# Moving the clamped key-sum preparation of the attention normaliser from the vector engine to GpSimd

A Trainium2 kernel in raw Bass, reviewed for correctness before it was run.

## The reference

~~~python
import numpy as np
import jax
import jax.numpy as jnp
def _softmax(x, axis=-1):
    return jax.nn.softmax(x, axis=axis)
def _gelu(x):
    return jax.nn.gelu(x, approximate=True)
def _silu(x):
    return jax.nn.silu(x)
def _sigmoid(x):
    return jax.nn.sigmoid(x)
def _layernorm(x, axis=-1, eps=1e-05):
    m = jnp.mean(x, axis=axis, keepdims=True)
    v = jnp.var(x, axis=axis, keepdims=True)
    return (x - m) / jnp.sqrt(v + eps)
def _scatter_add(tgt, idx, src, axis=0):
    return tgt.at[idx].add(src)
def _segment_sum(src, seg, n):
    return jax.ops.segment_sum(src, seg, n)
kernel_name = 'mk_adaln_d1_jaxref_r8_21106e'
def setup_inputs(seed: int=0):
    np.random.seed(seed)
    _w = jnp.asarray
    def _L0_attn_setup():
        import jax, jax.numpy as jnp
        import numpy as np
        N, L, D, A, F, B = (4, 512, 128, 128, 512, 8)
        EPS_LN = 1e-06
        EPS_Z = 1e-06
        def _layernorm(x, scale, bias):
            m = jnp.mean(x, axis=-1, keepdims=True)
            v = jnp.mean(jnp.square(x - m), axis=-1, keepdims=True)
            return (x - m) * jax.lax.rsqrt(v + EPS_LN) * scale + bias
        def _block(x, p):
            Wq, bq, Wk, bk, Wv, bv, Wo, bo, ln1_s, ln1_b, Wf1, bf1, Wf2, bf2, ln2_s, ln2_b = p
            residual = x
            q = jnp.einsum('nld,da->nla', x, Wq) + bq
            k = jnp.einsum('nld,da->nla', x, Wk) + bk
            v = jnp.einsum('nld,da->nla', x, Wv) + bv
            Q = jax.nn.elu(q) + 1.0
            K = jax.nn.elu(k) + 1.0
            KV = jnp.einsum('nsh,nsh->nh', K, v)
            Ksum = jnp.sum(K, axis=1)
            Z = 1.0 / (Q * Ksum[:, None, :] + EPS_Z)
            V = Q * KV[:, None, :] * Z
            attn = jax.nn.gelu(jnp.einsum('nla,ad->nld', V, Wo) + bo)
            x = _layernorm(attn + residual, ln1_s, ln1_b)
            residual = x
            h = jax.nn.gelu(jnp.einsum('nld,df->nlf', x, Wf1) + bf1)
            ff = jax.nn.gelu(jnp.einsum('nlf,fd->nld', h, Wf2) + bf2)
            x = _layernorm(ff + residual, ln2_s, ln2_b)
            return (x, None)
        key = jax.random.key(seed)
        ks = jax.random.split(key, 10)
        s = 0.02
        x = jax.random.normal(ks[0], (N, L, D), dtype=jnp.float32)
        Wq = jax.random.normal(ks[1], (B, D, A), dtype=jnp.float32) * s
        Wk = jax.random.normal(ks[2], (B, D, A), dtype=jnp.float32) * s
        Wv = jax.random.normal(ks[3], (B, D, A), dtype=jnp.float32) * s
        Wo = jax.random.normal(ks[4], (B, A, D), dtype=jnp.float32) * s
        Wf1 = jax.random.normal(ks[5], (B, D, F), dtype=jnp.float32) * s
        Wf2 = jax.random.normal(ks[6], (B, F, D), dtype=jnp.float32) * s
        return {'x': x, 'Wq': Wq, 'bq': jnp.zeros((B, A), jnp.float32), 'Wk': Wk, 'bk': jnp.zeros((B, A), jnp.float32), 'Wv': Wv, 'bv': jnp.zeros((B, A), jnp.float32), 'Wo': Wo, 'bo': jnp.zeros((B, D), jnp.float32), 'ln1_s': jnp.ones((B, D), jnp.float32), 'ln1_b': jnp.zeros((B, D), jnp.float32), 'Wf1': Wf1, 'bf1': jnp.zeros((B, F), jnp.float32), 'Wf2': Wf2, 'bf2': jnp.zeros((B, D), jnp.float32), 'ln2_s': jnp.ones((B, D), jnp.float32), 'ln2_b': jnp.zeros((B, D), jnp.float32)}
    _L0_attn_in = _L0_attn_setup()
    def _L0_ffn_setup():
        import jax, jax.numpy as jnp
        import numpy as np
        TOP_K = 2
        key = jax.random.key(seed)
        ks = jax.random.split(key, 8)
        B, S, H, F, E = (1, 128, 128, 128, 8)
        Fs = 2 * F
        s = lambda k, shape, scale: jax.random.normal(k, shape, dtype=jnp.float32) * scale
        return {'x': s(ks[0], (B, S, H), 1.0), 'router_w': s(ks[1], (H, E), 0.02), 'gate_w': s(ks[2], (E, H, F), 0.02), 'up_w': s(ks[3], (E, H, F), 0.02), 'down_w': s(ks[4], (E, F, H), 0.02), 'shared_gate_w': s(ks[5], (H, Fs), 0.02), 'shared_up_w': s(ks[6], (H, Fs), 0.02), 'shared_down_w': s(ks[7], (Fs, H), 0.02)}
    _L0_ffn_in = _L0_ffn_setup()
    _L0_c = _w((lambda *s: np.random.randn(*s).astype(np.float32) * 0.05)(8, 128))
    _L0_wmod = _w((lambda *s: np.random.randn(*s).astype(np.float32) * 0.05)(128, 6 * 128) * 128 ** (-0.5))
    _d = {'L0_attn_x': _L0_attn_in['x'], 'L0_attn_Wq': _L0_attn_in['Wq'], 'L0_attn_bq': _L0_attn_in['bq'], 'L0_attn_Wk': _L0_attn_in['Wk'], 'L0_attn_bk': _L0_attn_in['bk'], 'L0_attn_Wv': _L0_attn_in['Wv'], 'L0_attn_bv': _L0_attn_in['bv'], 'L0_attn_Wo': _L0_attn_in['Wo'], 'L0_attn_bo': _L0_attn_in['bo'], 'L0_attn_ln1_s': _L0_attn_in['ln1_s'], 'L0_attn_ln1_b': _L0_attn_in['ln1_b'], 'L0_attn_Wf1': _L0_attn_in['Wf1'], 'L0_attn_bf1': _L0_attn_in['bf1'], 'L0_attn_Wf2': _L0_attn_in['Wf2'], 'L0_attn_bf2': _L0_attn_in['bf2'], 'L0_attn_ln2_s': _L0_attn_in['ln2_s'], 'L0_attn_ln2_b': _L0_attn_in['ln2_b'], 'L0_ffn_router_w': _L0_ffn_in['router_w'], 'L0_ffn_gate_w': _L0_ffn_in['gate_w'], 'L0_ffn_up_w': _L0_ffn_in['up_w'], 'L0_ffn_down_w': _L0_ffn_in['down_w'], 'L0_ffn_shared_gate_w': _L0_ffn_in['shared_gate_w'], 'L0_ffn_shared_up_w': _L0_ffn_in['shared_up_w'], 'L0_ffn_shared_down_w': _L0_ffn_in['shared_down_w'], 'L0_c': _L0_c, 'L0_wmod': _L0_wmod}
    _x0 = _d['L0_attn_x']
    _d['L0_attn_x'] = jax.random.normal(jax.random.fold_in(jax.random.key(seed), 1), (8, 256, 128), dtype=_x0.dtype)
    del _x0
    return _d
def reference(L0_attn_x, L0_attn_Wq, L0_attn_bq, L0_attn_Wk, L0_attn_bk, L0_attn_Wv, L0_attn_bv, L0_attn_Wo, L0_attn_bo, L0_attn_ln1_s, L0_attn_ln1_b, L0_attn_Wf1, L0_attn_bf1, L0_attn_Wf2, L0_attn_bf2, L0_attn_ln2_s, L0_attn_ln2_b, L0_ffn_router_w, L0_ffn_gate_w, L0_ffn_up_w, L0_ffn_down_w, L0_ffn_shared_gate_w, L0_ffn_shared_up_w, L0_ffn_shared_down_w, L0_c, L0_wmod):
    def _L0_attn_ref(x, Wq, bq, Wk, bk, Wv, bv, Wo, bo, ln1_s, ln1_b, Wf1, bf1, Wf2, bf2, ln2_s, ln2_b):
        import jax, jax.numpy as jnp
        import numpy as np
        N, L, D, A, F, B = (4, 512, 128, 128, 512, 8)
        EPS_LN = 1e-06
        EPS_Z = 1e-06
        def _layernorm(x, scale, bias):
            m = jnp.mean(x, axis=-1, keepdims=True)
            v = jnp.mean(jnp.square(x - m), axis=-1, keepdims=True)
            return (x - m) * jax.lax.rsqrt(v + EPS_LN) * scale + bias
        def _block(x, p):
            Wq, bq, Wk, bk, Wv, bv, Wo, bo, ln1_s, ln1_b, Wf1, bf1, Wf2, bf2, ln2_s, ln2_b = p
            residual = x
            q = jnp.einsum('nld,da->nla', x, Wq) + bq
            k = jnp.einsum('nld,da->nla', x, Wk) + bk
            v = jnp.einsum('nld,da->nla', x, Wv) + bv
            Q = jax.nn.elu(q) + 1.0
            K = jax.nn.elu(k) + 1.0
            KV = jnp.einsum('nsh,nsh->nh', K, v)
            Ksum = jnp.sum(K, axis=1)
            Z = 1.0 / (Q * Ksum[:, None, :] + EPS_Z)
            V = Q * KV[:, None, :] * Z
            attn = jax.nn.gelu(jnp.einsum('nla,ad->nld', V, Wo) + bo)
            x = _layernorm(attn + residual, ln1_s, ln1_b)
            residual = x
            h = jax.nn.gelu(jnp.einsum('nld,df->nlf', x, Wf1) + bf1)
            ff = jax.nn.gelu(jnp.einsum('nlf,fd->nld', h, Wf2) + bf2)
            x = _layernorm(ff + residual, ln2_s, ln2_b)
            return (x, None)
        params = (Wq, bq, Wk, bk, Wv, bv, Wo, bo, ln1_s, ln1_b, Wf1, bf1, Wf2, bf2, ln2_s, ln2_b)
        out, _ = jax.lax.scan(_block, x, params)
        return out
    def _L0_ffn_ref(x, router_w, gate_w, up_w, down_w, shared_gate_w, shared_up_w, shared_down_w):
        import jax, jax.numpy as jnp
        import numpy as np
        TOP_K = 2
        B, S, H = x.shape
        N = B * S
        xf = x.reshape(N, H)
        scores = jax.nn.softmax(xf @ router_w, axis=-1)
        topk_scores, topk_idx = jax.lax.top_k(scores, TOP_K)
        E = scores.shape[-1]
        combine = jnp.zeros((N, E), dtype=x.dtype).at[jnp.arange(N)[:, None], topk_idx].add(topk_scores)
        g = jnp.einsum('nh,ehf->enf', xf, gate_w)
        u = jnp.einsum('nh,ehf->enf', xf, up_w)
        y = jnp.einsum('enf,efh->enh', jax.nn.silu(g) * u, down_w)
        routed = jnp.einsum('enh,ne->nh', y, combine)
        shared = jax.nn.silu(xf @ shared_gate_w) * (xf @ shared_up_w) @ shared_down_w
        return (shared + routed).reshape(B, S, H)
    x = L0_attn_x
    mod = (_silu(L0_c) @ L0_wmod).reshape(L0_c.shape[0], 6, 1, -1)
    sa, ca, ga, sb, cb, gb = (mod[:, 0], mod[:, 1], mod[:, 2], mod[:, 3], mod[:, 4], mod[:, 5])
    ga = (2 * (ga >= 0) - 1) * jnp.maximum(jnp.abs(ga), 0.25)
    gb = (2 * (gb >= 0) - 1) * jnp.maximum(jnp.abs(gb), 0.25)
    h = _layernorm(x, axis=-1) * (1 + ca) + sa
    x = x + ga * _L0_attn_ref(h, L0_attn_Wq, L0_attn_bq, L0_attn_Wk, L0_attn_bk, L0_attn_Wv, L0_attn_bv, L0_attn_Wo, L0_attn_bo, L0_attn_ln1_s, L0_attn_ln1_b, L0_attn_Wf1, L0_attn_bf1, L0_attn_Wf2, L0_attn_bf2, L0_attn_ln2_s, L0_attn_ln2_b)
    h = _layernorm(x, axis=-1) * (1 + cb) + sb
    x = x + gb * _L0_ffn_ref(h, L0_ffn_router_w, L0_ffn_gate_w, L0_ffn_up_w, L0_ffn_down_w, L0_ffn_shared_gate_w, L0_ffn_shared_up_w, L0_ffn_shared_down_w)
    return x
_drawn_inputs = setup_inputs
def setup_inputs(seed=0):
    import zlib
    import numpy as np
    out = dict(_drawn_inputs(seed))
    spreads = {'L0_attn_bq': (0.0, 2.0),
     'L0_attn_bk': (0.0, 0.8),
     'L0_attn_bv': (0.0, 0.8),
     'L0_attn_bo': (0.0, 0.1),
     'L0_attn_ln1_s': (1.0, 0.2),
     'L0_attn_ln1_b': (0.0, 0.1),
     'L0_attn_bf1': (0.0, 0.8),
     'L0_attn_bf2': (0.0, 0.1),
     'L0_attn_ln2_s': (1.0, 0.2),
     'L0_attn_ln2_b': (0.0, 0.1)}
    factors = {'L0_attn_Wq': 64.0,
     'L0_attn_Wk': 8.0,
     'L0_attn_Wv': 8.0,
     'L0_attn_Wo': 6.46,
     'L0_attn_Wf1': 2.947,
     'L0_ffn_router_w': 8.0,
     'L0_ffn_gate_w': 8.0,
     'L0_ffn_up_w': 8.0,
     'L0_ffn_down_w': 8.0,
     'L0_ffn_shared_gate_w': 8.0,
     'L0_ffn_shared_up_w': 8.0,
     'L0_ffn_shared_down_w': 8.0}
    for name, (base, spread) in spreads.items():
        noise = np.random.default_rng([zlib.crc32(name.encode()), seed]).standard_normal(out[name].shape)
        drawn = base * np.exp(spread * noise) if base else spread * noise
        out[name] = jnp.asarray(drawn.astype(out[name].dtype))
    for name, factor in factors.items():
        out[name] = (out[name] * factor).astype(out[name].dtype)
    return out
~~~

## The kernel before

This version passed the check below.

Parts that the change does not touch are left out, as marked.

~~~python
import math
from contextlib import ExitStack
import concourse.bass as bass
from concourse import mybir
ALU = mybir.AluOpType
ACT = mybir.ActivationFunctionType
F32 = mybir.dt.float32
F32R = mybir.dt.float32r
BF16 = mybir.dt.bfloat16
AX_X = mybir.AxisListType.X
P = 128
NB, L, D = 8, 256, 128
LAYERS, F = 8, 512
E = 8
G = 512
CH = NB * L // G
HB = G // L
T = G // P
FJ = F // P
NI = LAYERS * CH
SHARED = 2
U = SHARED + E
EPS_LN, EPS_Z, EPS_MOD = 1e-6, 1e-6, 1e-5
LN_SET = "natural_log_exp_and_others"
def adaln_block(nc, x, w_qkv, w_o, w_f1, w_f2, v_a, v_bo, v_ln1, v_bf1, v_bf2, v_ln2, c_t, w_mod,
                w_router, w_unit, ident_in, select_in, lower_in, out):
    with ExitStack() as ctx:
        def sb(name, shape, dt=F32):
            return ctx.enter_context(nc.sbuf_tensor(name, shape, dt))
        def sem(name):
            return ctx.enter_context(nc.semaphore(name))
        ident = sb("ident", [P, P])
        wqkv = sb("wqkv", [P, 3 * P])
        wo = sb("wo", [P, P])
        wf1 = sb("wf1", [P, F])
        wf2 = sb("wf2", [P, FJ, P])
        va = sb("va", [P, 3])
        vbo = sb("vbo", [P, 1])
        vln1 = sb("vln1", [P, 2])
        vbf1 = sb("vbf1", [P, FJ])
        vbf2 = sb("vbf2", [P, 1])
        vln2 = sb("vln2", [P, 2])
        x0 = sb("x0", [P, CH, T, D])
        xs = [sb(f"xs{c}", [P, G]) for c in range(CH)]
        x2 = [sb(f"x2_{c}", [P, G]) for c in range(CH)]
        vt = [sb(f"vt{c}", [P, G]) for c in range(CH)]
        ek, eq = sb("ek", [P, G]), sb("eq", [P, G])
        mk, mq = sb("mk", [P, G]), sb("mq", [P, G])
        kk, qk, kv_full = sb("kk", [P, G]), sb("qk", [P, G]), sb("kv_full", [P, G])
        lden, dd = sb("lden", [P, G]), sb("dd", [P, G])
        bk1, elu_q_sb, kpos = sb("bk1", [P, 1]), sb("elu_q_sb", [P, G]), sb("kpos", [P, HB])
        ksum, kvsum, rk = sb("ksum", [P, HB]), sb("kvsum", [P, HB]), sb("rk", [P, HB])
        nck = sb("nck", [P, HB])
        g1, y1, g2, y2 = sb("g1", [P, G]), sb("y1", [P, G]), sb("g2", [P, G]), sb("y2", [P, G])
        hid = sb("hid", [P, FJ, G])
        xh = {k: sb(f"xh{k}", [P, T, D]) for k in "BDF"}
        rows = ["I0", "I1", "I2", "I3", "B", "D", "F0", "F1"]
        st = {k: sb(f"st{k}", [P, T, 6]) for k in rows}
        dif, sq, dif2, mean = ({k: sb(f"{name}{k}", [P, T]) for k in rows}
                                   for name in ("dif", "sq", "dif2", "mean"))
        ve = {k: sb(f"ve{k}", [P, T]) for k in rows}
        rs = {k: sb(f"rs{k}", [P, T]) for k in rows}
        c_eps, c_lneps, c_half = sb("c_eps", [P, 1]), sb("c_lneps", [P, 1]), sb("c_half", [P, T])
        ct, sct = sb("ct", [P, NB]), sb("sct", [P, NB])
        wmod = sb("wmod", [P, 6 * D])
        mod = sb("mod", [P, 6, NB])
        m1 = sb("m1", [P, 2, NB])
        gt = sb("gt", [P, 2, NB])
        gsg, gab = sb("gsg", [P, 2, NB]), sb("gab", [P, 2, NB])
        wr = sb("wr", [P, E])
        wu = sb("wu", [P, U, 3, P])
        wu_hi, wu_lo = sb("wu_hi", [P, U, 3, P], F32R), sb("wu_lo", [P, U, 3, P], F32R)
        h_hi = [sb(f"h_hi{i}", [P, G], F32R) for i in range(2)]
        h_lo = [sb(f"h_lo{i}", [P, G], F32R) for i in range(2)]
        sel32, sel = sb("sel32", [3 * E, E * P]), sb("sel", [3 * E, E * P], BF16)
        lower = sb("lower", [P, E * E])
        zf = sb("zf", [P, G])
        hf = [sb(f"hf{c}", [P, G]) for c in range(CH)]
        mx, lg, ex = sb("mx", [P, T]), sb("lg", [P, T, E]), sb("ex", [P, T, E])
        sm, rsm = sb("sm", [P, T]), sb("rsm", [P, T])
        cmp_gt, cmp_eq = sb("cmp_gt", [P, T, E * E]), sb("cmp_eq", [P, T, E * E])
        cmp_lo, cmp_all = sb("cmp_lo", [P, T, E * E]), sb("cmp_all", [P, T, E * E])
        rank, comb, comb2 = sb("rank", [P, T, E]), sb("comb", [P, T, E]), sb("comb2", [P, T, E])
        res1, res2 = sb("res1", [P, T, E]), sb("res2", [P, T, E])
        cs = sb("cs", [P, T, 3, E], BF16)
        identb = sb("identb", [P, P], BF16)
        cst = [sb(f"cst{c}", [3 * E, G], BF16) for c in range(CH)]
        sg = [sb(f"sg{i}", [P, G]) for i in range(2)]
        su = [sb(f"su{i}", [P, G]) for i in range(2)]
        sc = [sb(f"sc{i}", [P, G]) for i in range(3)]
        sc_hi = [sb(f"sc_hi{i}", [P, G], F32R) for i in range(2)]
        sc_lo = [sb(f"sc_lo{i}", [P, G], F32R) for i in range(2)]
        yf = sb("yf", [P, G])
        ot = [sb(f"ot{i}", [P, T, D]) for i in range(2)]
        bank = [ctx.enter_context(nc.psum_tensor(f"bank{i}", [P, G], F32)) for i in range(8)]
        ps_k, ps_q, ps_v, ps_f0, ps_f1, ps_b, ps_d, ps_y = bank
        ps_ff = [ps_f0, ps_f1, ps_y, ps_k]
        gate_bank, up_bank = [ps_k, ps_f1], [ps_b, ps_f0]
        def gates(i):
            return gate_bank[i % 2] if i else ps_v
        ld = {k: sem(f"ld_{k}") for k in ("const", "mod", "moe", "wqkv", "va", "wo", "vbo", "vln1",
                                          "wf1", "vbf1", "wf2", "vbf2", "vln2")}
        ld["x0"] = [sem(f"ld_x0_{c}") for c in range(CH)]
        consts_set = sem("consts_set")
        silu_c, mod_mm, mod_copied, mod_done = sem("silu_c"), sem("mod_mm"), sem("mod_copied"), sem("mod_done")
        ga_parts = sem("ga_parts")
        k_mm, q_mm, v_mm = sem("k_mm"), sem("q_mm"), sem("v_mm")
        ek_ready, eq_ready = sem("ek_ready"), sem("eq_ready")
        bk1_ready, elu_q, kpos_ready = sem("bk1_ready"), sem("elu_q"), sem("kpos_ready")
        mk_ready, k_ready, mq_ready, q_ready = sem("mk_ready"), sem("k_ready"), sem("mq_ready"), sem("q_ready")
        rk_ready, kv_ready, nck_ready = sem("rk_ready"), sem("kv_ready"), sem("nck_ready")
        lden_ready, dd_ready, v_ready = sem("lden_ready"), sem("dd_ready"), sem("v_ready")
# ... lines 113 to 134 left out
        stored = [sem(f"stored{i}") for i in range(2)]
        x_rows = x.rearrange("(c h p j) d -> p c h j d", c=CH, h=HB, p=P)
        out_rows = out.rearrange("(c h p j) d -> p c h j d", c=CH, h=HB, p=P)
        def buf(k, n):
            return f"F{n % 2}" if k == "F" else f"I{n}" if k == "I" else k
# ... lines 140 to 148 left out
        def routed(i):
            return i // U * E + max(i % U - SHARED, 0)
        def run(extra, place):
            if extra and place in extra:
                extra[place]()
        def splits(i):
            return min(max(i - U, 0), CH * U - U - 2)
        def unit_done(eng, i):
            if i % U >= SHARED:
                eng.wait_ge(sc_ready, routed(i) + 1)
            else:
                eng.wait_ge(su_ready, i + 1)
        def slots(eng, one_slot, extra=None):
            one_slot(0, 0, 0, extra)
            for s in range(1, CH - 1):
# ... lines 164 to 171 left out
        def _(sp):
            for c in range(CH):
                x0_rows = x0[:, c, :, :].rearrange("p (h j) d -> p h j d", h=HB)
                sp.dma_start(x0_rows, x_rows[:, c]).then_inc(ld["x0"][c], 16)
                if c == 0:
                    sp.dma_start(ident[:], ident_in).then_inc(ld["const"], 16)
            def layer_loads(l, first):
                if not first:
                    sp.wait_ge(v_mm, CH * l)
                    sp.dma_start(wqkv[:], w_qkv[l]).then_inc(ld["wqkv"], 16)
                    sp.wait_ge(kv_ready, CH * l)
                    sp.wait_ge(elu_q, CH * l)
                    sp.wait_ge(bk1_ready, l)
                    sp.dma_start(va[:], v_a[l]).then_inc(ld["va"], 16)
# ... lines 186 to 191 left out
                if not first:
                    sp.wait_ge(x2_ready, HB * CH * l)
                sp.dma_start(vln1[:], v_ln1[l]).then_inc(ld["vln1"], 16)
                if not first:
# ... lines 196 to 217 left out
            for c in range(CH):
                sp.wait_ge(ot_ready, c + 1)
                ot_rows = ot[c % 2][:, :, :].rearrange("p (h j) d -> p h j d", h=HB)
                sp.dma_start(out_rows[:, c], ot_rows).then_inc(stored[c % 2], 16)
            for i in range(2):
                sp.wait_ge(stored[i], 16 * CH // 2)
        MOE_LOADS = 16 * (3 + U)
        @block.tensor
        def _(pe):
# ... lines 227 to 244 left out
            first_to_fm(0)
            def slot(s, c, l, extra=None):
                a, b, f, d = s, s - 1, s - 2, s - 3
                if has(a):
# ... lines 249 to 253 left out
                    elif has(a - 1):
                        pe.wait_ge(k_ready, a)
                    nc.tensor.matmul(ps_k[:], wqkv[:, 0:P], xs[c][:], start=True, stop=True).then_inc(k_mm, 1)
                    if has(a - 1):
                        pe.wait_ge(elu_q, a)
                    nc.tensor.matmul(ps_q[:], wqkv[:, P:2 * P], xs[c][:], start=True, stop=True).then_inc(q_mm, 1)
                    if has(a - 1):
# ... lines 261 to 275 left out
                def ff1(j):
# ... lines 277 to 282 left out
                    if j == 3:
                        pe.wait_ge(k_ready, a + 1 if has(a) else NI)
                        if not has(a):
                            pe.wait_ge(h_ready, 4 * f)
                    if j == 0:
                        for h in range(HB):
                            pe.wait_ge(x2_ready, HB * f + h + 1)
                            mm = nc.tensor.matmul(half(ps_ff[0], h), wf1[:, 0:P], half(x2[(c - 2) % CH], h),
                                                  start=True, stop=True)
# ... lines 292 to 306 left out
                if has(b):
                    pe.wait_ge(v_ready, b + 1)
                    if (c - 1) % CH == 0:
                        pe.wait_ge(ld["wo"], 4 * b + 16)
                    wait(pe, x2_ready, HB * b)
                    if isinstance(b, int) and b == 0:
                        pe.wait_ge(x_ready, CH)
# ... lines 314 to 334 left out
            def zf_to_tm(c):
                pe.wait_ge(zf_ready, c + 1)
                if c == 0:
                    pe.wait_ge(elu_q, NI)
                if c:
                    pe.wait_ge(lg_ready, c)
# ... lines 341 to 402 left out
            def up(i):
                c, u = divmod(i, U)
                if i == 0:
                    pe.wait_ge(x2_ready, HB * NI)
                if i == 1:
                    pe.wait_ge(g2_ready, NI)
# ... lines 409 to 411 left out
            def down(i):
                c, u = divmod(i, U)
                if u == 0 and c:
                    pe.wait_ge(yf_ready, HB * c)
                if i == 0:
                    pe.wait_ge(h_ready, FJ * NI)
# ... lines 418 to 439 left out
            def result_to_tm(c):
                pe.wait_ge(yf_ready, HB * (c + 1))
                pe.wait_ge(lg_ready, min(c + 2, CH))
                pe.wait_ge(x_new, min(c + 3, CH))
# ... lines 444 to 454 left out
            slot(NI + 1, 1, LAYERS, {"start": scores_0, "before ff2": unit_0})
            for i in range(CH * U):
                c, u = divmod(i, U)
                n = c + 1
                if u == 3 and n < CH:
                    zf_to_tm(n)
                if i == U + 2:
                    last_to_tm()
                if i:
                    gate(i)
                    up(i)
                    if u == 1:
                        weights_to_fm(c)
                    if i == U + 4:
                        last_to_fm()
                    if u == 6 and n < CH:
                        norm_to_fm(n)
                    if u == 7 and n < CH:
                        scores(n)
                    if i > 1:
                        down(i - 2)
                if u >= SHARED:
                    broadcast(i)
                if u == 4 and c:
                    result_to_tm(c - 1)
            down(CH * U - 2)
            down(CH * U - 1)
            result_to_tm(CH - 1)
        @block.scalar
        def _(act):
            act.dma_start(ct[:], c_t).then_inc(ld["mod"], 16)
            act.dma_start(wmod[:], w_mod).then_inc(ld["mod"], 16)
            act.dma_start(wqkv[:], w_qkv[0]).then_inc(ld["wqkv"], 16)
            act.dma_start(va[:], v_a[0]).then_inc(ld["va"], 16)
            act.wait_ge(ld["mod"], 32)
            nc.scalar.activation(sct[:], ct[:], ACT.Silu).then_inc(silu_c, 1)
            act.wait_ge(mod_done, 1)
            def first_norm(c):
                act.wait_ge(to_fm["I"], c + 1)
                for h in range(HB):
                    b = c * HB + h
                    ev = nc.scalar.activation(half(xs[c], h), half([ps_f0, ps_f1, ps_b, ps_d][c], h), ACT.Identity,
                                              bias=mod[:, 0, b:b + 1], scale=m1[:, 0, b:b + 1])
                ev.then_inc(x_ready, 1)
            def rest_of_first_norm():
                for c in range(1, CH):
                    first_norm(c)
            first_norm(0)
            act.wait_ge(consts_set, 3)
            def slot(s, c, l, extra=None):
                a, b, f, d = s, s - 1, s - 2, s - 3
                if has(d):
                    act.wait_ge(ff2_mm, d + 1)
                    if (c - 3) % CH == 0:
                        act.wait_ge(ld["vbf2"], 4 * d + 16)
                    nc.scalar.activation(g2[:], ps_f0[:], ACT.Gelu_apprx_tanh, bias=vbf2[:, 0:1]).then_inc(g2_ready, 1)
                run(extra, "start")
                if (has(a) or has(b)) and not (isinstance(s, int) and s == 1):
                    nc.scalar.preload_act_table_set(LN_SET)
                if has(b):
                    act.wait_ge(q_ready, b + 1)
                    nc.scalar.activation(lden[:], qk[:], ACT.Ln, bias=c_eps[:, 0:1]).then_inc(lden_ready, 1)
                    act.wait_ge(lden_ready, b + 1)
                    nc.scalar.activation(dd[:], lden[:], ACT.Exp, bias=c_lneps[:, 0:1], scale=-1.0).then_inc(dd_ready, 1)
                if has(a):
                    act.wait_ge(k_mm, a + 1)
                    if c == 0:
                        act.wait_ge(ld["va"], 4 * a + 16)
                    nc.scalar.activation(ek[:], ps_k[:], ACT.Exp, bias=va[:, 0:1]).then_inc(ek_ready, 1)
                    act.wait_ge(q_mm, a + 1)
                    nc.scalar.activation(eq[:], ps_q[:], ACT.Exp, bias=va[:, 1:2]).then_inc(eq_ready, 1)
                for j in range(FJ):
                    if has(f):
                        act.wait_ge(ff1_mm, 4 * f + j + 1)
                        if j == 0 and (c - 2) % CH == 0:
                            act.wait_ge(ld["vbf1"], 4 * f + 16)
                        nc.scalar.activation(hid[:, j, :], ps_ff[j][:], ACT.Gelu_apprx_tanh,
                                             bias=vbf1[:, j:j + 1]).then_inc(h_ready, 1)
                    if j == 0 and has(b):
                        act.wait_ge(wo_mm, b + 1)
                        if (c - 1) % CH == 0:
                            act.wait_ge(ld["vbo"], 4 * b + 16)
                        nc.scalar.activation(g1[:], ps_b[:], ACT.Gelu_apprx_tanh, bias=vbo[:, 0:1]).then_inc(g1_ready, 1)
                    if j == 1:
                        run(extra, "middle")
                    if j == 3 and has(d):
                        act.wait_ge(to_fm["D"], d + 1)
                        if (c - 3) % CH == 0:
                            act.wait_ge(ld["vln2"], 4 * d + 16)
                        nc.scalar.activation(xs[(c - 3) % CH][:], ps_d[:], ACT.Identity,
                                             bias=vln2[:, 1:2], scale=vln2[:, 0:1]).then_inc(x_ready, 1)
            slots(act, slot, {"middle": rest_of_first_norm})
            def second_norm(c):
                act.wait_ge(to_fm["F"], c + 1)
                for h in range(HB):
                    b = c * HB + h
                    ev = nc.scalar.activation(half(hf[c], h), half(ps_v, h), ACT.Identity,
                                              bias=mod[:, 3, b:b + 1], scale=m1[:, 1, b:b + 1])
                ev.then_inc(hf_ready, 1)
            def exponentials(c):
                act.wait_ge(lg_ready, c + 1)
                nc.scalar.activation(ex[:], lg[:], ACT.Exp).then_inc(ex_ready, 1)
            def weights(c):
                act.wait_ge(cst_mm, c + 1)
                nc.scalar.activation(cst[c][:], ps_v[:].bitcast(BF16)[0:3 * E, 0:G], ACT.Copy).then_inc(cst_ready, 1)
            def first_scores():
                second_norm(0)
                exponentials(0)
            slot(NI, 0, LAYERS)
            slot(NI + 1, 1, LAYERS, {"start": first_scores})
            act.wait_ge(ff2_mm, NI)
            nc.scalar.activation(g2[:], ps_f0[:], ACT.Gelu_apprx_tanh, bias=vbf2[:, 0:1]).then_inc(g2_ready, 1)
            for i in range(CH * U):
                c, u = divmod(i, U)
                n = c + 1
                act.wait_ge(gate_mm, i + 1)
                if i >= 2:
                    act.wait_ge(su_ready, i - 1)
                nc.scalar.activation(sg[i % 2][:], gates(i)[:], ACT.Silu).then_inc(sg_ready, 1)
                if splits(i) > splits(i - 1):
                    k = splits(i - 1)
                    unit_done(act, i - 1)
                    if k >= 2:
                        act.wait_ge(down_mm, i - 2)
                        act.wait_ge(sc_lo_ready, k - 1)
                    nc.scalar.activation(sc_hi[k % 2][:], sc[(i - 1) % 3][:], ACT.Copy).then_inc(sc_hi_ready, 1)
                if i == U + 4:
                    act.wait_ge(to_fm["D"], NI)
                    nc.scalar.activation(xs[CH - 1][:], ps_v[:], ACT.Identity,
                                         bias=vln2[:, 1:2], scale=vln2[:, 0:1]).then_inc(x_ready, 1)
                if u == 6 and n < CH:
                    second_norm(n)
                    act.wait_ge(hf_ready, n + 1)
                    if n > 2:
                        act.wait_ge(up_mm, (n - 1) * U)
                        act.wait_ge(h_lo_ready, n - 2)
                    nc.scalar.activation(h_hi[n % 2][:], hf[n][:], ACT.Copy).then_inc(h_hi_ready, 1)
                if u == 8 and n < CH:
                    exponentials(n)
                if u == 1:
                    weights(c)
                if c == 0:
                    nc.scalar.activation(wu_hi[:, u, :, :], wu[:, u, :, :], ACT.Copy).then_inc(wu_hi_ready, 1)
        @block.gpsimd
        def _(pool):
            nc.gpsimd.memset(c_half[:], -0.5).then_inc(consts_set, 1)
            nc.gpsimd.memset(c_eps[:], EPS_Z).then_inc(consts_set, 1)
            nc.gpsimd.memset(c_lneps[:], math.log(EPS_Z)).then_inc(consts_set, 1)
            pool.wait_ge(consts_set, 3)
            def rstd(k, n):
                pool.wait_ge(var_ready[k], n + 1)
                nc.gpsimd.tensor_tensor(rs[buf(k, n)][:], ve[buf(k, n)][:], c_half[:], ALU.pow).then_inc(rstd_ready[k], 1)
            for c in range(CH):
                rstd("I", c)
            def slot(s, c, l, extra=None):
                a, b, d = s, s - 1, s - 3
                if has(d):
                    pool.wait_ge(g2_ready, d + 1)
                    nc.gpsimd.tensor_tensor(y2[:], g2[:], x2[(c - 3) % CH][:], ALU.add).then_inc(y2_ready, 1)
                    rstd("D", d)
                if has(b):
                    pool.wait_ge(g1_ready, b + 1)
                    nc.gpsimd.tensor_tensor(y1[:], g1[:], xs[(c - 1) % CH][:], ALU.add).then_inc(y1_ready, 1)
                if has(a):
                    pool.wait_ge(k_ready, a + 1)
                    pool.wait_ge(elu_q, a + 1)
                    for h in range(HB):
                        qh = nc.gpsimd.tensor_scalar(half(qk, h), half(elu_q_sb, h), 1.0, ksum[:, h:h + 1],
                                                     ALU.add, ALU.mult)
                    qh.then_inc(q_ready, 1)
                run(extra, "end")
                if has(b):
                    rstd("B", b)
            slots(pool, slot)
            slot(NI, 0, LAYERS, {"end": lambda: rstd("F", 0)})
            slot(NI + 1, 1, LAYERS)
            pool.wait_ge(g2_ready, NI)
            nc.gpsimd.tensor_tensor(y2[:], g2[:], x2[CH - 1][:], ALU.add).then_inc(y2_ready, 1)
            def split_weights(u):
                pool.wait_ge(wu_hi_ready, u + 1)
                nc.gpsimd.tensor_tensor(wu_lo[:, u, :, :], wu[:, u, :, :], wu_hi[:, u, :, :].bitcast(F32),
                                        ALU.subtract).then_inc(wu_lo_ready, 1)
            def split_h(c):
                if c > 2:
                    pool.wait_ge(up_mm, (c - 1) * U)
                pool.wait_ge(h_hi_ready, c)
                nc.gpsimd.tensor_tensor(h_lo[c % 2][:], hf[c][:], h_hi[c % 2][:].bitcast(F32),
                                        ALU.subtract).then_inc(h_lo_ready, 1)
            for u in range(4):
                split_weights(u)
            rstd("F", 1)
            for u in range(4, 7):
                split_weights(u)
            split_h(1)
            for u in range(7, U):
                split_weights(u)
            for i in range(U, CH * U - 2):
                c, u = divmod(i, U)
                n = c + 1
                if i == U + 2:
                    rstd("D", NI - 1)
                if n < CH:
                    if u == 4:
                        rstd("F", n)
                    if u == 7:
                        split_h(n)
                k = splits(i)
                pool.wait_ge(sc_hi_ready, k + 1)
                if k >= 2:
                    pool.wait_ge(down_mm, i - 1)
                nc.gpsimd.tensor_tensor(sc_lo[k % 2][:], sc[i % 3][:], sc_hi[k % 2][:].bitcast(F32),
                                        ALU.subtract).then_inc(sc_lo_ready, 1)
        @block.vector
        def _(dve):
            def stats(k, n, src, eps):
# ... lines 670 to 676 left out
                nc.vector.scalar_tensor_tensor(out=sq[q][:], in0=s_even[:, :, 1], scalar=D * eps, in1=s_odd[:, :, 1],
                                               op0=ALU.add, op1=ALU.add).then_inc(agg_done[k], 1)
                dve.wait_ge(agg_done[k], 3 * n + 1)
                nc.vector.scalar_tensor_tensor(out=dif2[q][:], in0=dif[q][:], scalar=0.25, in1=dif[q][:],
                                               op0=ALU.mult, op1=ALU.mult).then_inc(agg_done[k], 1)
                dve.wait_ge(agg_done[k], 3 * n + 2)
                nc.vector.scalar_tensor_tensor(out=ve[q][:], in0=sq[q][:], scalar=1.0 / D, in1=dif2[q][:],
                                               op0=ALU.mult, op1=ALU.add).then_inc(var_ready[k], 1)
                nc.vector.scalar_tensor_tensor(out=mean[q][:], in0=dif[q][:], scalar=-0.5, in1=s_even[:, :, 0],
                                               op0=ALU.mult, op1=ALU.add).then_inc(agg_done[k], 1)
            def normalize(k, n, src):
                q = buf(k, n)
# ... lines 689 to 696 left out
            def modulation():
# ... lines 698 to 700 left out
                for i, (cc, gg) in enumerate(((1, 2), (4, 5))):
                    nc.vector.tensor_scalar(m1[:, i, :], mod[:, cc, :], 1.0, None, ALU.add).then_inc(ga_parts, 1)
                    nc.vector.tensor_scalar(gsg[:, i, :], mod[:, gg, :], 0.0, 2.0, ALU.is_ge, ALU.mult).then_inc(ga_parts, 1)
                    nc.vector.scalar_tensor_tensor(out=gab[:, i, :], in0=mod[:, gg, :], scalar=-1.0, in1=mod[:, gg, :],
                                                   op0=ALU.mult, op1=ALU.max).then_inc(ga_parts, 1)
                dve.wait_ge(ga_parts, 6)
                nc.vector.tensor_scalar(gab[:], gab[:], 0.25, None, ALU.max).then_inc(ga_parts, 1)
                dve.wait_ge(ga_parts, 7)
                nc.vector.scalar_tensor_tensor(out=gt[:], in0=gsg[:], scalar=-1.0, in1=gab[:],
                                               op0=ALU.add, op1=ALU.mult).then_inc(mod_done, 1)
            for c in range(CH):
                dve.wait_ge(ld["x0"][c], 16)
# ... lines 713 to 717 left out
            normalize("I", CH - 1, x0[:, CH - 1])
            def slot(s, c, l, extra=None):
                a, b, f, d = s, s - 1, s - 2, s - 3
                if has(f):
                    dve.wait_ge(to_fm["B"], f + 1)
                    if (c - 2) % CH == 0:
                        dve.wait_ge(ld["vln1"], 4 * f + 16)
                    for h in range(HB):
                        nc.vector.tensor_scalar(half(x2[(c - 2) % CH], h), half(ps_b, h), vln1[:, 0:1], vln1[:, 1:2],
                                                ALU.mult, ALU.add).then_inc(x2_ready, 1)
                if has(b):
                    dve.wait_ge(nck_ready, b + 1)
                    dve.wait_ge(dd_ready, b + 1)
                    for h in range(HB):
                        vv = nc.vector.tensor_scalar(half(vt[(c - 1) % CH], h), half(dd, h), 1.0,
                                                     nck[:, h:h + 1], ALU.subtract, ALU.mult)
                    vv.then_inc(v_ready, 1)
                run(extra, "before the last norm")
                if has(d):
                    dve.wait_ge(to_tm["D"], d + 1)
                    stats("D", d, tiles(ps_d), EPS_LN)
                if has(a):
                    if c == 0:
                        dve.wait_ge(ld["va"], 16 * l + 16)
                        nc.vector.tensor_scalar(bk1[:], va[:, 0:1], 1.0, None, ALU.add).then_inc(bk1_ready, 1)
                    dve.wait_ge(ek_ready, a + 1)
                    nc.vector.tensor_scalar(mk[:], ek[:], 1.0, None, ALU.min).then_inc(mk_ready, 1)
                    if c == 0:
                        dve.wait_ge(bk1_ready, l + 1)
                    dve.wait_ge(eq_ready, a + 1)
                    nc.vector.tensor_scalar(mq[:], eq[:], 1.0, -1.0, ALU.min, ALU.add).then_inc(mq_ready, 1)
                    dve.wait_ge(mk_ready, a + 1)
                    for h in range(HB):
                        kh = nc.vector.scalar_tensor_tensor(out=half(kk, h), in0=half(ps_k, h), scalar=bk1[:, 0:1],
                                                            in1=half(mk, h), op0=ALU.add, op1=ALU.max,
                                                            accum_out=ksum[:, h:h + 1])
                    kh.then_inc(k_ready, 1)
                if has(d):
                    normalize("D", d, tiles(ps_d))
                run(extra, "after the last norm")
                if has(a):
                    dve.wait_ge(mq_ready, a + 1)
                    nc.vector.scalar_tensor_tensor(out=elu_q_sb[:], in0=ps_q[:], scalar=va[:, 1:2], in1=mq[:],
                                                   op0=ALU.add, op1=ALU.max).then_inc(elu_q, 1)
                if has(b):
                    dve.wait_ge(to_tm["B"], b + 1)
                    stats("B", b, tiles(ps_b), EPS_LN)
                if has(a):
                    dve.wait_ge(k_ready, a + 1)
                    nc.vector.tensor_scalar(kpos[:], ksum[:], 1e-30, None, ALU.max).then_inc(kpos_ready, 1)
                    dve.wait_ge(v_mm, a + 1)
                    for h in range(HB):
                        kv = nc.vector.scalar_tensor_tensor(out=half(kv_full, h), in0=half(ps_v, h), scalar=va[:, 2:3],
                                                            in1=half(kk, h), op0=ALU.add, op1=ALU.mult,
                                                            accum_out=kvsum[:, h:h + 1])
                    kv.then_inc(kv_ready, 1)
                    dve.wait_ge(kpos_ready, a + 1)
                    nc.vector.reciprocal(rk[:], kpos[:]).then_inc(rk_ready, 1)
                run(extra, "within the first norm")
                if has(b):
                    normalize("B", b, tiles(ps_b))
                if has(a):
                    dve.wait_ge(kv_ready, a + 1)
                    dve.wait_ge(rk_ready, a + 1)
                    nc.vector.scalar_tensor_tensor(out=nck[:], in0=kvsum[:], scalar=-1.0, in1=rk[:],
                                                   op0=ALU.mult, op1=ALU.mult).then_inc(nck_ready, 1)
            slots(dve, slot)
            STEPS = 12
            def step(n, op):
                op.then_inc(rt, 1)
                dve.wait_ge(rt, n)
            def scaled(c):
                dve.wait_ge(x_ready, NI + c + 1)
                for h in range(HB):
                    b = c * HB + h
                    z = nc.vector.tensor_scalar(half(zf, h), half(xs[c], h), gt[:, 0, b:b + 1], None, ALU.mult)
                z.then_inc(zf_ready, 1)
            def residual(c):
                dve.wait_ge(to_tm["F"], c + 1)
                nc.vector.tensor_tensor(x0[:, c], tiles(ps_q), x0[:, c], ALU.add).then_inc(x_new, 1)
            def residual_stats(c):
                dve.wait_ge(x_new, c + 1)
                stats("F", c, x0[:, c], EPS_MOD)
            def second_norm(c):
                if c:
                    dve.wait_ge(to_fm["F"], c)
                normalize("F", c, x0[:, c])
            own = lg[:].unsqueeze(3).to_broadcast([P, T, E, E])
            other = lg[:].unsqueeze(2).to_broadcast([P, T, E, E])
            low = lower[:].rearrange("p (a b) -> p a b", a=E).unsqueeze(1).to_broadcast([P, T, E, E])
            def v4(t):
                return t[:].rearrange("p t (a b) -> p t a b", a=E)
            def route_scores(c):
                n = STEPS * c
                dve.wait_ge(score_mm, c + 1)
                score = ps_q[:, 0:T * E].rearrange("p (t e) -> p t e", t=T)
                step(n + 1, nc.vector.tensor_reduce(mx[:], score, AX_X, ALU.max))
                nc.vector.tensor_tensor(lg[:], score, mx[:].unsqueeze(2).to_broadcast([P, T, E]),
                                        ALU.subtract).then_inc(lg_ready, 1)
# ... lines 817 to 819 left out
            def route_compare(c):
                n = STEPS * c
                step(n + 3, nc.vector.tensor_tensor(v4(cmp_lo), v4(cmp_eq), low, ALU.mult))
                step(n + 4, nc.vector.tensor_tensor(cmp_all[:], cmp_gt[:], cmp_lo[:], ALU.add))
            def route_ranks(c):
                n = STEPS * c
                step(n + 5, nc.vector.tensor_reduce(rank[:], v4(cmp_all), AX_X, ALU.add))
                dve.wait_ge(ex_ready, c + 1)
                step(n + 6, nc.vector.tensor_reduce(sm[:], ex[:], AX_X, ALU.add))
                nc.vector.reciprocal(rsm[:], sm[:])
                step(n + 7, nc.vector.scalar_tensor_tensor(out=comb[:], in0=rank[:], scalar=1.5, in1=ex[:],
# ... lines 831 to 842 left out
            def mixture_sum(c):
                dve.wait_ge(down_mm, (c + 1) * U)
                for h in range(HB):
                    b = c * HB + h
                    nc.vector.tensor_scalar(half(yf, h), half(ps_y, h), gt[:, 1, b:b + 1], None,
                                            ALU.mult).then_inc(yf_ready, 1)
            def result(c):
                dve.wait_ge(out_tm, c + 1)
                if c >= 2:
                    dve.wait_ge(stored[c % 2], 16 * (c // 2))
                nc.vector.tensor_tensor(ot[c % 2][:], tiles(ps_q), x0[:, c], ALU.add).then_inc(ot_ready, 1)
            def consts_and_scores_0():
                dve.wait_ge(ld["moe"], MOE_LOADS)
# ... lines 856 to 911 left out
def kernel(**inputs):
# ... lines 913 to 951 left out
    args = [nc.dram_tensor(k, a.shape, mybir.dt.from_np(a.dtype), kind="ExternalInput").ap() for k, a in arrays.items()]
    result = nc.dram_tensor("out_0", (NB * L, D), F32, kind="ExternalOutput").ap()
# ... lines 954 to 957 left out
~~~

## The change

The change takes a small per-chunk operation off the busy vector queue. GpSimd already waits for the key sums in order to build `qk`, so it now also forms `kpos` as `ksum` plus a tiny constant held in a new `c_tiny` tile. The vector engine goes straight to the key-value product and waits on `kpos_ready` only before the reciprocal. The count on `consts_set` rises to four to cover the extra constant.

~~~diff
--- before.py
+++ after.py
@@ -60,8 +60,9 @@
                                    for name in ("dif", "sq", "dif2", "mean"))
         ve = {k: sb(f"ve{k}", [P, T]) for k in rows}
         rs = {k: sb(f"rs{k}", [P, T]) for k in rows}
         c_eps, c_lneps, c_half = sb("c_eps", [P, 1]), sb("c_lneps", [P, 1]), sb("c_half", [P, T])
+        c_tiny = sb("c_tiny", [P, HB])
         ct, sct = sb("ct", [P, NB]), sb("sct", [P, NB])
         wmod = sb("wmod", [P, 6 * D])
         mod = sb("mod", [P, 6, NB])
         m1 = sb("m1", [P, 2, NB])
@@ -499,9 +500,9 @@
             def rest_of_first_norm():
                 for c in range(1, CH):
                     first_norm(c)
             first_norm(0)
-            act.wait_ge(consts_set, 3)
+            act.wait_ge(consts_set, 4)
             def slot(s, c, l, extra=None):
                 a, b, f, d = s, s - 1, s - 2, s - 3
                 if has(d):
                     act.wait_ge(ff2_mm, d + 1)
@@ -599,9 +600,10 @@
         def _(pool):
             nc.gpsimd.memset(c_half[:], -0.5).then_inc(consts_set, 1)
             nc.gpsimd.memset(c_eps[:], EPS_Z).then_inc(consts_set, 1)
             nc.gpsimd.memset(c_lneps[:], math.log(EPS_Z)).then_inc(consts_set, 1)
-            pool.wait_ge(consts_set, 3)
+            nc.gpsimd.memset(c_tiny[:], 1e-30).then_inc(consts_set, 1)
+            pool.wait_ge(consts_set, 4)
             def rstd(k, n):
                 pool.wait_ge(var_ready[k], n + 1)
                 nc.gpsimd.tensor_tensor(rs[buf(k, n)][:], ve[buf(k, n)][:], c_half[:], ALU.pow).then_inc(rstd_ready[k], 1)
             for c in range(CH):
@@ -615,10 +617,11 @@
                 if has(b):
                     pool.wait_ge(g1_ready, b + 1)
                     nc.gpsimd.tensor_tensor(y1[:], g1[:], xs[(c - 1) % CH][:], ALU.add).then_inc(y1_ready, 1)
                 if has(a):
+                    pool.wait_ge(elu_q, a + 1)
                     pool.wait_ge(k_ready, a + 1)
-                    pool.wait_ge(elu_q, a + 1)
+                    nc.gpsimd.tensor_tensor(kpos[:], ksum[:], c_tiny[:], ALU.add).then_inc(kpos_ready, 1)
                     for h in range(HB):
                         qh = nc.gpsimd.tensor_scalar(half(qk, h), half(elu_q_sb, h), 1.0, ksum[:, h:h + 1],
                                                      ALU.add, ALU.mult)
                     qh.then_inc(q_ready, 1)
@@ -762,10 +765,8 @@
                 if has(b):
                     dve.wait_ge(to_tm["B"], b + 1)
                     stats("B", b, tiles(ps_b), EPS_LN)
                 if has(a):
-                    dve.wait_ge(k_ready, a + 1)
-                    nc.vector.tensor_scalar(kpos[:], ksum[:], 1e-30, None, ALU.max).then_inc(kpos_ready, 1)
                     dve.wait_ge(v_mm, a + 1)
                     for h in range(HB):
                         kv = nc.vector.scalar_tensor_tensor(out=half(kv_full, h), in0=half(ps_v, h), scalar=va[:, 2:3],
                                                             in1=half(kk, h), op0=ALU.add, op1=ALU.mult,
~~~

## The check

The check is the build for the chip, then a run in the instruction-level simulator with its race detector on. The run must end, and the outputs must be finite and agree with the reference within bounds. The ways it can end:

A. it passes
B. a data race: two accesses to the same memory (SBUF, PSUM or DRAM) that nothing orders, a PSUM bank conflict among them
C. a semaphore race: a wait that different increments can meet, or an increment or clear that is not ordered with a wait and can change what the wait sees
D. deadlock or hang: instructions wait on each other for ever, whether the build finds the cycle, the simulator stops, or the run times out
E. NaN or inf turns up in an output or on the way
F. wrong values: finite, but they differ from the reference by more than the check allows
G. a read of memory that was never written or still holds another tile's data, or an access out of bounds
H. the build refuses the kernel: no space, an operand or instruction that the hardware rules do not allow, or a check of the builder such as low-precision accumulation
I. the chip stops the program with an error

## The review, before the run

**`c_tiny` and `consts_set`.** Four Pool memsets each add 1, and both visible waiters now ask for 4. Pool passes `pool.wait_ge(consts_set, 4)` before any use of `c_tiny`. Safe. The tile is [P, 2] fp32, so space is not a concern.

**`kpos`, Pool to DVE.** Pool's add increments `kpos_ready` once per trip with `has(a)`. DVE waits `kpos_ready, a + 1` before `reciprocal(rk[:], kpos[:])`. That is 32 increments from one producer, with matching waits.

**`kpos` reuse.** Pool overwrites it in slot a+1, after waiting on `g1_ready` for that slot's b, which is the old a. That chain runs back through `wo_mm`, `v_ready`, `nck_ready` and `rk_ready`, so the old reciprocal has finished. Safe.

**`ksum` reuse.** DVE writes it again in slot a+1. In slot a it has already waited on `kpos_ready`, which covers Pool's new read. The `qk` reads are covered by `q_ready` to `lden` to `dd_ready`, which DVE waits for at the top of the next slot. Safe.

**Deadlock.** In a slot, Pool needs `g2_ready`, the D variance, `g1_ready`, `elu_q` and `k_ready` before `kpos`. DVE issues its contributions to all of these before its `kpos_ready` wait. Swapping the `elu_q` and `k_ready` waits changes nothing, since both were required anyway. No cycle.

**Numerics.** `ksum` is a sum of elu+1 values, hence non-negative. Adding 1e-30 matches the old `max` to rounding.

**`kk`, DVE to DVE.** This is the place that deserves the least trust. The two `kh` instructions write `half(kk, h)`, and the last one increments `k_ready`. The `kv` instructions read the same bytes through `in1=half(kk, h)`.

Before the change, `dve.wait_ge(k_ready, a + 1)` stood between them. It was written next to `kpos`, but it was also the completion wait for `kk`. The change deletes it along with the `kpos` line.

Slot 0 shows what remains, with a = 0 and no b, f or d:
- DVE issues `bk1`, `mk` and `mq`, waits `mk_ready, 1`, then issues both `kh`.
- It waits `mq_ready, 1`. `mq` was issued before `kh`, so this says nothing about `kh`.
- It issues `elu_q_sb`, without waiting on `elu_q` itself.
- `stats("B", ...)` and `normalize("D", ...)` are skipped.
- It waits `v_mm, 1`. That comes from the V matmul, which needs `xs` and `wqkv`. The visible PE waits before it concern trip a-1 and are absent here, and nothing visible makes it depend on `k_ready, 1`.
- It issues `kv`, reading `kk`.

The new `kpos_ready` wait would imply `k_ready` through Pool, but it comes after both `kv` instructions. In later slots, `to_tm["B"]` might carry `k_ready` through PE's `ff1(3)` wait, depending on omitted lines. That cannot help slot 0.

Same-engine program order is not enough. The Trainium skill's VectorE page says the drain between DVE operations does not make a same-engine read-after-write safe. It also says that one intervening DVE operation removed the staleness on silicon, and `elu_q_sb` does intervene. So the chip might give right values, while a detector that orders by semaphores still sees an unordered pair.

The kernel's own style supports that reading. `mk_ready`, `mq_ready`, `rk_ready` and the old `kpos_ready` are DVE-to-DVE waits, kept even with other operations in between.

**Rest.** `kvsum` to `nck` keeps its `kv_ready` and `rk_ready` waits. Pool touches no PSUM. Shapes and dtypes of the new `tensor_tensor` agree.

Chances: A 16%, B 76%, C 2%, D 2%, E 1%, F 1%, G 1%, H 1%, I 0%.

Forecast: B

## The result

The version failed with a data race.

~~~text
RaceCondition: Single-core race (core 0)
READ(kk) without proper synchronization with prior op WRITE(kk) which is DVE instruction #65, but this READ is only synchronized with DVE instructions through #64.
Prior Instruction I-2274 : DVE TensorScalarPtr wait:S[mk_ready]>=1 out=[dt.float32@kk_set:[[512, 128], [1, 256]], dt.float32@ksum_set:[[2, 128], [1, 1]]] in=[dt.float32@bank0_set:[[512, 128], [1, 256]], dt.float32@bk1_set:[[1, 128], [1, 1]], dt.float32@mk_set:[[512, 128], [1, 256]]] op0=AluOpType.add reverse0=False op1=AluOpType.max reverse1=False apply_transpose=False is_tensor_scalar_addr=False is_scalar_tensor_tensor=True is_tensor_tensor_scan=False negate_second_output=False 
Current Instruction I-2279 : DVE TensorScalarPtr wait:S[v_mm]>=1 out=[dt.float32@kv_full_set:[[512, 128], [1, 256]], dt.float32@kvsum_set:[[2, 128], [1, 1]]] in=[dt.float32@bank2_set:[[512, 128], [1, 256]], dt.float32@va_set+2:[[3, 128], [1, 1]], dt.float32@kk_set:[[512, 128], [1, 256]]] op0=AluOpType.add reverse0=False op1=AluOpType.mult reverse1=False apply_transpose=False is_tensor_scalar_addr=False is_scalar_tensor_tensor=True is_tensor_tensor_scan=False negate_second_output=False 
~~~

## The repair

A later version passed the same check. Against the failing version:

~~~diff
--- before.py
+++ after.py
@@ -760,18 +760,19 @@
                 run(extra, "after the last norm")
                 if has(a):
                     dve.wait_ge(mq_ready, a + 1)
                     nc.vector.scalar_tensor_tensor(out=elu_q_sb[:], in0=ps_q[:], scalar=va[:, 1:2], in1=mq[:],
                                                    op0=ALU.add, op1=ALU.max).then_inc(elu_q, 1)
                 if has(b):
                     dve.wait_ge(to_tm["B"], b + 1)
                     stats("B", b, tiles(ps_b), EPS_LN)
                 if has(a):
+                    dve.wait_ge(k_ready, a + 1)
                     dve.wait_ge(v_mm, a + 1)
                     for h in range(HB):
                         kv = nc.vector.scalar_tensor_tensor(out=half(kv_full, h), in0=half(ps_v, h), scalar=va[:, 2:3],
                                                             in1=half(kk, h), op0=ALU.add, op1=ALU.mult,
                                                             accum_out=kvsum[:, h:h + 1])
                     kv.then_inc(kv_ready, 1)
                     dve.wait_ge(kpos_ready, a + 1)
                     nc.vector.reciprocal(rk[:], kpos[:]).then_inc(rk_ready, 1)
                 run(extra, "within the first norm")
~~~

## Why

**The lost ordering.** On the vector engine, the two `kh` instructions write `half(kk, h)`, and the second one increments `k_ready`. The two `kv` instructions later read the same bytes through `in1=half(kk, h)`.

In the passing version, two lines stood ahead of the `kv` loop:

`dve.wait_ge(k_ready, a + 1)`
`nc.vector.tensor_scalar(kpos[:], ksum[:], 1e-30, None, ALU.max).then_inc(kpos_ready, 1)`

The wait served two readers: `kpos`, which reads `ksum`, and `kv`, which reads `kk`. The change moved the `kpos` work to GpSimd and deleted both lines. GpSimd has its own `k_ready` wait for `ksum`, but in trip a = 0 the `kk` read on the vector engine lost its only visible completion wait.

**How the message comes about.** The prior instruction carries `wait:S[mk_ready]>=1` and the current one `wait:S[v_mm]>=1`. The code writes these as `a + 1`, so both belong to a = 0. Neither `kk` operand shows an offset, while `va_set+2` does, so both are the h = 0 halves.

For a = 0 in slot 0, with b, f and d absent, the vector engine does this:
- It issues `bk1`, `mk`, `mq` and the two `kh`.
- It waits for `mq_ready` at 1 and issues `elu_q_sb`.
- It skips `stats("B", ...)` and `normalize("D", ...)`.
- It waits for `v_mm` at 1 and issues `kv`.

The last wait on one of its own results before `kv` is `mq_ready`. In code order `mq` is the last compute instruction before the first `kh`. That fits the message: the write is DVE instruction #65, and the read is synchronized only through #64.

The report also shows that `v_mm` at 1 carries no knowledge of `kh`. The `kpos_ready` wait, now met by GpSimd, would carry it, because GpSimd waits for `k_ready` before `kpos`. However, `dve.wait_ge(kpos_ready, a + 1)` stands after the `kv` loop, which is too late.

**The repair.** The only line added is `dve.wait_ge(k_ready, a + 1)`, ahead of the `v_mm` wait. The increment belongs to the second `kh`, and the passing run accepts it as covering both halves, as it did before the change. This is a cure and not a way to quiet the check: `kv` is now held until the writers of its operand have completed.

The added wait does not undo the purpose of the change, since `kpos` stays on GpSimd.

**What has nothing to do with it.** `c_tiny`, the `consts_set` count of 4, the swapped order of the `elu_q` and `k_ready` waits on GpSimd, and the `ALU.add` in place of `ALU.max` all remain in the version that passed.

**Not settled.** The run stopped at the pair in trip a = 0. Whether later trips also race is not shown. There `to_tm["B"]` may carry `k_ready` through the tensor engine, which depends on lines left out. Moving the `kpos_ready` wait above the `kv` loop might also order the pair, at the price of waiting for GpSimd; not run.

## On a chip

Harm on a chip is possible in principle but doubtful for this spacing: the Trainium skill's VectorE page reports stale same-engine reads when consecutive DVE operations have no semaphore between them, and says one intervening DVE operation removed the staleness. In trip a = 0 two DVE instructions lie between each `kh` and the `kv` that reads its half, so the measured hazard would probably not appear, though the page gives this as a measurement and not a guarantee. No chip run of this kernel is shown.

## The review in hindsight

The review named the fault, the pair of instructions and the letter. The deciding step was to treat the deleted wait as possibly serving more than its neighbour: "It was written next to `kpos`, but it was also the completion wait for `kk`."

It then walked slot 0 with a = 0 and asked of each remaining wait which instruction it proves complete. It found that `mq` was issued before `kh`, that `elu_q_sb` is issued without waiting for its own increment, and that `v_mm` at 1 has no visible link to `k_ready`. The message confirms this: the read is synchronized only through the instruction numbered just before the first `kh`.

It also noticed that `kpos_ready` would imply `k_ready` but is waited for too late. Choosing the first slot, where the waits that might rescue later slots are absent, let it reach a verdict without the omitted lines. The places it called safe are unchanged in the version that passed.

## What to carry to other kernels

When an operation moves to another engine and takes its wait along, list every later instruction on the old engine that relied on that wait, not only the one written beside it. For each same-engine read-after-write off the tensor engine, find the semaphore wait or explicit drain that proves the writer complete: program order on the vector engine did not satisfy the race detector here, and the Trainium skill's VectorE page says the drain between DVE operations does not make such a read safe. Check the first trip separately, because waits that depend on an earlier trip are absent there, and a wait that implies the needed one helps only if it stands before the read.
